# A change to a kernel

A Trainium2 kernel in Tile. Each change is traced through the code before it is run; then its result is given, and at the end why.

## The inputs

The reference program's inputs, by name, type and shape:

~~~text
x: float32 [4, 56, 56, 96]
L0_conv_norm_w: float32 [96]
L0_conv_norm_b: float32 [96]
L0_conv_in_w: float32 [384, 96]
L0_conv_out_w: float32 [96, 192]
L0_conv_ssm_dtw: float32 [4, 192, 12]
L0_conv_ssm_dtb: float32 [4, 192]
L0_conv_ssm_xw: float32 [4, 44, 192]
L0_conv_ssm_Alog: float32 [4, 192, 16]
L0_conv_ssm_D: float32 [4, 192]
L0_conv_dir_w: float32 [4]
L0_conv_norm2_w: float32 [96]
L0_conv_norm2_b: float32 [96]
L0_conv_ffn_w1: float32 [384, 96]
L0_conv_ffn_b1: float32 [384]
L0_conv_ffn_w2: float32 [96, 384]
L0_conv_ffn_b2: float32 [96]
L1_conv_dw_w: float32 [96, 1, 3, 3]
L1_conv_dw_b: float32 [96]
L1_conv_bn1_g: float32 [96]
L1_conv_bn1_b: float32 [96]
L1_conv_bn1_m: float32 [96]
L1_conv_bn1_v: float32 [96]
L1_conv_pw_w: float32 [96, 96]
L1_conv_pw_b: float32 [96]
L1_conv_bn2_g: float32 [96]
L1_conv_bn2_b: float32 [96]
L1_conv_bn2_m: float32 [96]
L1_conv_bn2_v: float32 [96]
L1_conv_ln_g: float32 [96]
L1_conv_ln_b: float32 [96]
L1_conv_in_proj_w: float32 [384, 96]
L1_conv_conv_w: float32 [192, 1, 3, 3]
L1_conv_conv_b: float32 [192]
L1_conv_x_proj_w: float32 [4, 38, 192]
L1_conv_dt_w: float32 [4, 192, 6]
L1_conv_dt_b: float32 [4, 192]
L1_conv_A_logs: float32 [768, 16]
L1_conv_Ds: float32 [768]
L1_conv_out_norm_g: float32 [192]
L1_conv_out_norm_b: float32 [192]
L1_conv_out_proj_w: float32 [96, 192]
L1_conv_fus_w: float32 [96, 192]
L1_conv_fus_b: float32 [96]
L1_conv_fus_ln_g: float32 [96]
L1_conv_fus_ln_b: float32 [96]
L2_attn_Wqkv: float32 [96, 288]
L2_attn_bqkv: float32 [288]
L2_attn_Wff: float32 [96, 96]
L2_attn_bff: float32 [96]
L2_ffn_W1: float32 [384, 96]
L2_ffn_b1: float32 [384]
L2_ffn_W2: float32 [96, 384]
L2_ffn_b2: float32 [96]
L3_attn_Wqkv: float32 [96, 288]
L3_attn_bqkv: float32 [288]
L3_attn_Wff: float32 [96, 96]
L3_attn_bff: float32 [96]
L3_ffn_W1: float32 [384, 96]
L3_ffn_b1: float32 [384]
L3_ffn_W2: float32 [96, 384]
L3_ffn_b2: float32 [96]
~~~

## The kernel

This version passes the check below. Parts that the changes do not touch are left out, as marked.

~~~python
from contextlib import ExitStack
from itertools import chain
import numpy as np
import concourse.bass as bass
import concourse.tile as tile
from concourse import mybir
from concourse._compat import with_exitstack
from concourse.masks import make_identity
F32 = mybir.dt.float32
F16 = mybir.dt.float16
BF16 = mybir.dt.bfloat16
F8 = mybir.dt.float8e5
# ... lines 13 to 16 left out
HS = 56
L = HS * HS
C = 96
DI = 192
NS = 16
NE = 2
NG = 3
NQ = 4
NT = 112
CW = 448
CR = CW // HS
NCW = L // CW
# ... lines 29 to 39 stand in the diff
    def __init__(self, rows):
        self.rows, self.parts, self.at, self.n = rows, [], {}, 0
    def add(self, name, a):
        a = np.asarray(a)
        a = a.reshape(a.shape[0], -1)
        if a.shape[0] < self.rows:
            a = np.concatenate([a, np.zeros((self.rows - a.shape[0], a.shape[1]), a.dtype)], 0)
        self.at[name] = (self.n, a.shape[1])
        self.parts.append(a)
        self.n += a.shape[1]
    def array(self):
        return np.ascontiguousarray(np.concatenate(self.parts, 1))
# ... lines 52 to 54 left out
def lay_out(i):
    i = {k: np.asarray(v) for k, v in i.items()}
    c96, c128, w96, w128, q96, q128 = Cols(C), Cols(128), Cols(C), Cols(128), Cols(C), Cols(128)
    p0, p1 = "L0_conv_", "L1_conv_"
    for n in ("norm_w", "norm_b", "norm2_w", "norm2_b", "ffn_b2"):
        c96.add("0" + n, i[p0 + n][:, None])
    for n in (
        "dw_b bn1_g bn1_b bn1_m bn1_v pw_b bn2_g bn2_b bn2_m bn2_v ln_g ln_b fus_b fus_ln_g fus_ln_b"
    ).split():
        c96.add("1" + n, i[p1 + n][:, None])
    c96.add("1dw_w", i[p1 + "dw_w"].reshape(C, 9))
    for l in "23":
        c96.add(l + "bq", i[f"L{l}_attn_bqkv"][:C, None])
        c96.add(l + "bff", i[f"L{l}_attn_bff"][:, None])
        c96.add(l + "b2", i[f"L{l}_ffn_b2"][:, None])
        c128.add(l + "b1", i[f"L{l}_ffn_b1"].reshape(3, 128).T)
# ... lines 71 to 80 left out
    wd = np.zeros((2, 4, 128, WD), np.float32)
    for l, (xw, dw, db, al, dd) in enumerate(scan):
        r = RANK[l]
        for k in range(4):
# ... lines 85 to 89 left out
            wt = np.zeros((128, C), np.float32)
            for e in range(NE):
                wt[64 * e + 32 : 64 * e + 32 + r] = dw[k].T[:, C * e : C * e + C]
            bias = np.zeros((128, NE), np.float32)
# ... lines 94 to 104 left out
    ):
        c128.add(n + "a", v[:128])
        c128.add(n + "b", v[128:])
    w96.add("0in", _in_blocks(i[p0 + "in_w"].T))
    w96.add("1in", _in_blocks(i[p1 + "in_proj_w"].T))
    w96.add("0w1", i[p0 + "ffn_w1"].T)
# ... lines 111 to 119 left out
    for l in "23":
        w96.add(l + "qkv", i[f"L{l}_attn_Wqkv"])
        w96.add(l + "ff", i[f"L{l}_attn_Wff"])
        q96.add(l + "w1", i[f"L{l}_ffn_W1"].T)
        q128.add(l + "w2", i[f"L{l}_ffn_W2"].T.reshape(3, 128, C).transpose(1, 0, 2))
    bqkv = np.stack([i[f"L{l}_attn_bqkv"] for l in "23"])
    cols = {"c96": c96, "c128": c128, "w96": w96, "w128": w128, "q96": q96, "q128": q128}
    arrays = {"x": np.ascontiguousarray(i["x"]).reshape(NB, L, C), "bqkv": bqkv, "wd": wd}
    arrays.update({k: v.array() for k, v in cols.items()})
    return arrays, {k: v.at for k, v in cols.items()}
class Net:
    def __init__(self, ctx, tc, aps, at, out):
        self.tc, self.nc, self.aps, self.at, self.out = tc, tc.nc, aps, at, out
        pool = lambda name, **kw: ctx.enter_context(tc.tile_pool(name=name, **kw))
        self.const = pool("const", bufs=1)
        self.big = pool("big", bufs=1)
        self.psum = pool("psum", bufs=1, space=bass.MemoryType.PSUM)
        self.dram = pool("dram", bufs=1, space=bass.MemoryType.DRAM)
        self.setup()
        self.dg = None
        self.U = [self.big.tile([C, L], F32, name=f"U{e}") for e in range(NE)]
        self.Y = [self.big.tile([C, L], F32, name=f"Y{e}") for e in range(NE)]
        self.sp = pool("scan", bufs=2)
        self.wp = pool("work", bufs=2)
        d = lambda name, *shape: [self.dram.tile(list(shape), F32, name=f"{name}{i}") for i in range(NB)]
# ... lines 145 to 151 stand in the diff
        a, n = self.at[group][name]
        return self.tiles[group][:, a : a + n]
    def fold(self, name, w, g=None):
        nc = self.nc
        n = w.shape[1]
        o = self.const.tile([C, n], F32, name=name)
        if g is not None:
            nc.vector.tensor_scalar_mul(o, w, g)
            w = o
        ps = self.ps()
        nc.tensor.matmul(ps[:C, :n], self.avg96, w, start=True, stop=True)
        nc.vector.tensor_tensor(o, w, ps[:C, :n], ALU.subtract)
        return o
    def fold_bias(self, name, w, b, extra=None):
        nc = self.nc
        o = self.const.tile([128, 3], F32, name=name)
        ps = self.ps()
        for m in range(3):
            nc.tensor.matmul(ps[:, m : m + 1], w[:, 128 * m : 128 * m + 128], b, start=True, stop=True)
        if extra is None:
# ... lines 172 to 175 left out
    def small(self, name, rows, cols, *terms):
        nc = self.nc
        o = self.const.tile([rows, cols], F32, name=name)
        ps = self.ps()
        for i, (a, b) in enumerate(terms):
            nc.tensor.matmul(ps[:rows, :cols], a, b, start=i == 0, stop=i == len(terms) - 1)
        nc.vector.tensor_copy(o, ps[:rows, :cols])
        return o
    def setup(self):
        nc, tc, const = self.nc, self.tc, self.const
        par = self.par
        self.tiles = {}
        for g in ("c96", "c128", "w128"):
            t = const.tile(list(self.aps[g].shape), F32, name=g)
            nc.scalar.dma_start(t, self.aps[g])
            self.tiles[g] = t
        self.qkv = const.tile([C + 1, 2, 3 * C], F32, name="qkv")
        for n in range(2):
            nc.scalar.dma_start(self.qkv[C : C + 1, n, :], self.aps["bqkv"][n : n + 1, :])
        self.ident = const.tile([128, 128], F32, name="ident")
# ... lines 196 to 204 left out
        self.avg96 = const.tile([C, C], F32, name="avg96")
        nc.vector.memset(self.avg96, 1.0 / C)
        self.cen96 = const.tile([C, C], F32, name="cen96")
        nc.vector.tensor_tensor(self.cen96, self.ident[:C, :C], self.avg96, ALU.subtract)
        self.avg192 = const.tile([128, 1], F32, name="avg192")
# ... lines 210 to 216 left out
        self.eps = {}
        for e in (1e-5, 1e-6):
            self.eps[e] = const.tile([128, 1], F32, name=f"eps{int(1e6 * e + 0.5)}")
# ... lines 220 to 239 left out
        self.cscale = const.tile([128, 4], F32, name="cscale")
        nc.vector.memset(self.cscale, 1.0)
        nc.vector.tensor_copy(self.cscale[:NS], w[:NS])
        self.skip = []
# ... lines 244 to 256 left out
        for n, bias in (("bn1", "1dw_b"), ("bn2", "1pw_b")):
# ... lines 258 to 261 left out
            nc.vector.tensor_tensor(s, s, par("c96", f"1{n}_g"), ALU.mult)
            nc.vector.tensor_tensor(t, par("c96", bias), par("c96", f"1{n}_m"), ALU.subtract)
            nc.vector.tensor_tensor(t, t, s, ALU.mult)
            nc.vector.tensor_tensor(t, t, par("c96", f"1{n}_b"), ALU.add)
            bn[n] = (s, t)
        self.bn1 = bn["bn1"]
        self.w1q = const.tile([C, 2, 3, 128], F8, name="w1q")
        self.w2q = const.tile([128, 2, 3, C], F8, name="w2q")
        self.b1q = const.tile([128, 2, 3], F32, name="b1q")
        self.b2q = const.tile([C, 2], F32, name="b2q")
        with tc.tile_pool(name="stage", bufs=1) as st:
# ... lines 273 to 278 left out
            for n, l in enumerate("23"):
                t = st.tile([128, 3], F8, name="b1s")
                nc.vector.tensor_copy(t, par("c128", l + "b1"), saturate=False)
                nc.vector.tensor_copy(self.b1q[:, n, :], t)
                t = st.tile([C, 1], F8, name="b2s")
                nc.vector.tensor_copy(t, par("c96", l + "b2"), saturate=False)
                nc.vector.tensor_copy(self.b2q[:, n : n + 1], t)
            t = st.tile(list(self.aps["w96"].shape), F32, name="w96")
            nc.scalar.dma_start(t, self.aps["w96"])
            self.tiles["w96"] = t
            c96 = lambda n: par("c96", n)
            self.in_w = [
                self.fold("in0", par("w96", "0in"), c96("0norm_w")),
                self.fold("in1", par("w96", "1in"), c96("1ln_g")),
            ]
            self.in_b = [
                self.fold_bias("inb0", par("w96", "0in"), c96("0norm_b")),
                self.fold_bias("inb1", par("w96", "1in"), c96("1ln_b")),
            ]
            self.w1 = self.fold("w1", par("w96", "0w1"), c96("0norm2_w"))
            self.b1 = self.fold_bias("b1", par("w96", "0w1"), c96("0norm2_b"), par("c128", "0b1"))
            self.wff = const.tile([C, 2, C], F32, name="wff")
            self.wqt = const.tile([C, 2, C], F32, name="wqt")
            for n, l in enumerate("23"):
                f = st.tile([C, 3 * C], F32, name="qkvf")
                w = par("w96", l + "qkv")
                ps = self.ps()
                nc.tensor.matmul(ps[:C, : 3 * C], self.avg96, w, start=True, stop=True)
                nc.vector.tensor_tensor(self.qkv[:C, n], w, ps[:C, : 3 * C], ALU.subtract)
                ps = self.ps()
                nc.tensor.transpose(ps[:C, :C], self.qkv[:C, n, :C], self.ident[:C, :C])
                nc.vector.tensor_copy(self.wqt[:, n], ps[:C, :C])
                nc.vector.tensor_copy(self.wff[:, n], par("w96", l + "ff"))
            s2, t2 = bn["bn2"]
            t = st.tile([C, C], F32, name="pws")
            nc.vector.tensor_scalar_mul(t, par("w96", "1pw"), s2)
            self.wc = self.small("wc", C, C, (t, par("w96", "1fa")))
            self.bf = self.small("bf", C, 1, (par("w96", "1fa"), t2))
            nc.vector.tensor_tensor(self.bf, self.bf, c96("1fus_b"), ALU.add)
            out = par("w96", "1out")
            self.wyg, self.wyb = [], []
            for n, s in (("a", slice(0, 128)), ("b", slice(128, DI))):
                rows = s.stop - s.start
                y = self.small("wy" + n, rows, C, (out[:, s], par("w96", "1fb")))
                for l, p in ((self.wyg, "1g"), (self.wyb, "1b")):
                    t = const.tile([rows, C], F32, name="w" + p + n)
                    nc.vector.tensor_scalar_mul(t, y, par("c128", p + n)[:rows])
                    l.append(t)
# ... lines 327 to 406 stand in the diff
        return ps
    def scans(self):
        nc, sp = self.nc, self.sp
        chunks = []
        for l in range(2):
            for i in range(NB):
                for n, (orient, rev) in enumerate(ORDER):
                    for step in range(NCS):
                        ch = Step()
                        ch.l, ch.i, ch.orient, ch.rev, ch.step = l, i, orient, rev, step
                        ch.k = 2 * orient + rev if l == 0 else orient + 2 * rev
                        ch.c = NCS - 1 - step if rev else step
# ... lines 419 to 440 stand in the diff
            b = self.spread_b(ch, q)
            v = sp.tile([128, NG, CS], F32, name="v", bufs=3)
            ahead = NQ * e + q not in OWN
            if ahead:
                nc.gpsimd.tensor_tensor(v[:, 2], ch.du[e][:, 2], ch.cb[q][:, 1], ALU.mult)
            return b, v, ahead
        nxt = begin(0)
        das = [decay(0, g) for g in range(NG)]
# ... lines 449 to 480 stand in the diff
                if g == 2 and ch.step < NCS - 1:
# ... lines 482 to 497 stand in the diff
            self.y = self.psum.tile([128, 512], F32, tag="y", name="y", bufs=1)[:, :CS]
        for n, g in enumerate((0, 1, 2, 2)):
            nc.tensor.matmul(
                self.y[32 * n : 32 * n + 32], self.four, hc[:, g], start=q == 0 or n == 3, stop=n == 3,
# ... lines 502 to 524 stand in the diff
        blocks = [slice(q * NT, (q + 1) * NT) for q in range(4)]
# ... lines 526 to 560 stand in the diff
        return t
    def diagonals(self, *weights):
        t = self.wp.tile([128, 9, 192], F32, name="dg", bufs=1)
        out, n = [], 0
        for w in weights:
            p = w.shape[0]
# ... lines 567 to 572 stand in the diff
    def conv(self, diag, win, lo, *parts):
        taps = [4, 0, 1, 2, 3, 5, 6, 7, 8]
        for n, tap in enumerate(taps):
            dy, dx = tap // 3 - 1, tap % 3 - 1
            x0, x1 = max(0, -dx), min(HS, HS - dx)
            for ps, r0, rows in parts:
                o = ps.rearrange("p (a b) -> p a b", b=HS)
                a, e = max(r0, -dy), min(r0 + rows, HS - dy)
                self.nc.tensor.matmul(
# ... lines 582 to 589 stand in the diff
        self.nc.sync.dma_start(
# ... lines 591 to 617 stand in the diff
        w2 = par("w128", "0w2").rearrange("p (m c) -> p m c", m=3)
        def part(c):
            s = slice(c * CW, (c + 1) * CW)
# ... lines 621 to 774 stand in the diff
                    return
# ... lines 776 to 809 stand in the diff
        else:
            nc.vector.tensor_tensor(self.g, self.g, ps, ALU.add)
    def attention(self, n):
        nc = self.nc
        m = C + 1
        def step(rows, *terms):
            ps = self.ps()[:rows, :C]
            nc.tensor.matmul(ps, *terms, start=True, stop=True)
# ... lines 818 to 872 stand in the diff
    shape, dtype = inputs["x"].shape, inputs["x"].dtype
    data, at = lay_out(inputs)
    nc = _bacc.Bacc("TRN2", target_bir_lowering=False, num_devices=1)
    arrays, aps = {}, {}
    for name, a in data.items():
        arrays[f"in_{name}_dram"] = a
        aps[name] = nc.dram_tensor(
            f"in_{name}_dram", a.shape, mybir.dt.from_np(a.dtype), kind="ExternalInput"
        ).ap()
    out = nc.dram_tensor("out_0_dram", (NB, L, C), mybir.dt.from_np(dtype), kind="ExternalOutput").ap()
    with tile.TileContext(nc) as tc:
        tile_net(tc, aps, at, out)
    r = _run(nc, [arrays], core_ids=[0])
    return r.results[0]["out_0_dram"].reshape(shape)
~~~

## The check

Each version is built for the chip and then run in the instruction-level simulator with its race detector on. The run must end, and the outputs must be finite and agree with the reference within bounds. A version can fail by a data race, a semaphore race, a deadlock, NaN or inf, wrong values, a read of memory that it has not written, or a refusal by the build. The simulator fills memory that was never written with NaN and refuses most reads of bytes that still belong to an earlier tile. Tile gives a tile its slot at its first write; tiles of one tag take their slots in the order in which the code first writes them, while other ready work may be reordered; a deadlock over slots is found when the kernel is built.

## Change 1, to the kernel above

~~~diff
--- before.py
+++ after.py
@@ -29,11 +29,13 @@
 CS = 448
 NCS = L // CS
 RANK = (12, 6)
-NW = 10
-NWIN = 2
-UNITS = 4 * NCS * NE * NG * NQ
-OWN = (5, 6)
-LAST = NE * NG * NQ
+NW = 13
+NWIN = 3
+OWN = (4, 5)
+FULL = 4 * NCS * NE * NQ - 13
+TURNS = (150, 150, 150, 150, 150, 220, 220, 220)
+BANKS = 2
+DEPTH = 3
 ORDER = ((0, 0), (0, 1), (1, 0), (1, 1))
 WD = NE * 128 + C + NE + NE * NQ * NG
 class Cols:
@@ -145,7 +147,7 @@
         self.xd, self.xrd = d("x", C, L), d("xr", C, L)
         self.ud, self.zd, self.yd, self.md = d("u", DI, L), d("z", DI, L), d("y", DI, L), d("m", DI, L)
     def ps(self):
-        return self.psum.tile([128, 512], F32, tag="ps", name="ps", bufs=3)
+        return self.psum.tile([128, 512], F32, tag="ps", name="ps", bufs=BANKS)
     def w(self, rows=128):
         return self.wp.tile([128, CW], F32, tag="w", name="w", bufs=NW)[:rows]
     def par(self, group, name):
@@ -327,80 +329,118 @@
     def in_order(self, a, orient, lo, n):
         a = a.rearrange("p (h w) -> p w h" if orient else "p (h w) -> p h w", w=HS)
         return a[:, lo // HS : (lo + n) // HS, :]
+    def pp(self):
+        return self.psum.tile([128, 512], F32, tag="pp", name="pp", bufs=1)[:, :CS]
     def project_step(self, ch):
+        ch.ps = self.pp()
+        for e in range(NE):
+            self.nc.tensor.matmul(
+                ch.ps.rearrange("p (a b) -> p a b", b=HS), ch.par.wx[:, e],
+                self.in_order(self.U[e], ch.orient, ch.c * CS, CS), start=e == 0, stop=e == NE - 1,
+            )
+    def parameters(self, ch):
         nc, sp = self.nc, self.sp
-        l, i, k = ch.l, ch.i, ch.k
         if ch.first:
             for n in range(4):
                 a = slice(n * L // 4, (n + 1) * L // 4)
                 for e in range(NE):
-                    nc.sync.dma_start(self.U[e][:, a], self.ud[i][C * e : C * e + C, a])
+                    nc.sync.dma_start(self.U[e][:, a], self.ud[ch.i][C * e : C * e + C, a])
         if ch.step == 0:
+            self.p = p = Step()
             wd = sp.tile([128, WD], F32, name="wd")
-            nc.sync.dma_start(wd, self.aps["wd"][l, k])
+            nc.sync.dma_start(wd, self.aps["wd"][ch.l, ch.k])
             a = NE * 128
-            self.wx = wd[:C, :a].rearrange("p (e m) -> p e m", e=NE)
-            self.wt = wd[:, a : a + C]
+            p.wx = wd[:C, :a].rearrange("p (e m) -> p e m", e=NE)
+            p.wt = wd[:, a : a + C]
             a += C
-            self.dtb = wd[:C, a : a + NE]
-            na = sp.tile([128, NE, NQ, NG], F32, name="na")
-            nc.scalar.activation(na.rearrange("p e q g -> p (e q g)"), wd[:, a + NE :], AF.Exp)
-            nc.gpsimd.tensor_scalar_mul(na, na, -1.0)
-            self.na = na
-            self.carry = sp.tile([128, NE, NQ, NG], F32, name="carry")
-        ch.na, ch.carry, ch.wt, ch.dtb = self.na, self.carry, self.wt, self.dtb
-        ps = self.ps()[:, :CS]
-        for e in range(NE):
-            nc.tensor.matmul(
-                ps.rearrange("p (a b) -> p a b", b=HS), self.wx[:, e],
-                self.in_order(self.U[e], ch.orient, ch.c * CS, CS), start=e == 0, stop=e == NE - 1,
-            )
+            p.dtb = wd[:C, a : a + NE]
+            p.alog = wd[:, a + NE :]
+            p.na = sp.tile([128, NE, NQ, NG], F32, name="na")
+            p.carry = sp.tile([128, NE, NQ, NG], F32, name="carry")
+        ch.par = self.p
+    def rows(self, ch):
+        nc, sp, p = self.nc, self.sp, ch.par
+        if ch.step == 0:
+            na = p.na.rearrange("p e q g -> p (e q g)")
+            nc.scalar.activation(na, p.alog, AF.Exp)
+            nc.vector.tensor_scalar_mul(na, na, -1.0)
         ch.cf = sp.tile([128, CS], F32, name="cf")
-        if l == 0:
-            nc.scalar.activation(ch.cf, ps, AF.Copy, scale=self.cscale[:, k : k + 1])
+        if ch.l == 0:
+            nc.scalar.activation(ch.cf, ch.ps, AF.Copy, scale=self.cscale[:, ch.k : ch.k + 1])
         else:
-            nc.scalar.copy(ch.cf, ps)
+            nc.scalar.copy(ch.cf, ch.ps)
+    def step_sizes(self, ch):
+        nc = self.nc
         ch.cd = self.dram.tile([2 * NS, CS], F32, tag="cd", name="cd", bufs=3)
         nc.sync.dma_start(ch.cd, ch.cf[: 2 * NS])
-    def step_sizes(self, ch):
-        nc, sp = self.nc, self.sp
-        r = RANK[ch.l]
-        ch.dtc, ch.dd = [], []
-        ps = [self.ps()[:C, :CS] for e in range(NE)]
+        self.step_size(ch, 0)
+    def step_size(self, ch, e):
+        rows = slice(64 * e + 32, 64 * e + 32 + RANK[ch.l])
+        ch.ps = self.pp()[:C]
+        self.nc.tensor.matmul(ch.ps, ch.par.wt[rows], ch.cf[rows], start=True, stop=True)
+    def softplus(self, ch):
         for e in range(NE):
-            rows = slice(64 * e + 32, 64 * e + 32 + r)
-            nc.tensor.matmul(ps[e], ch.wt[rows], ch.cf[rows], start=True, stop=True)
-        for e in range(NE):
-            dt = sp.tile([C, CS], F32, name="dtc")
-            nc.scalar.activation(dt, ps[e], AF.Softplus, bias=ch.dtb[:, e : e + 1])
-            d = self.dram.tile([2, C, CS], F32, tag="dd", name="dd", bufs=4)
-            nc.sync.dma_start(d[0], dt)
+            if e:
+                self.step_size(ch, e)
+            dt = self.sp.tile([C, CS], F32, name="dtc")
+            self.nc.scalar.activation(dt, ch.ps, AF.Softplus, bias=ch.par.dtb[:, e : e + 1])
             ch.dtc.append(dt)
-            ch.dd.append(d)
     def times_u(self, ch, e):
-        nc = self.nc
         du = self.sp.tile([C, CS], F32, name="duc")
-        nc.gpsimd.tensor_tensor(
+        self.nc.gpsimd.tensor_tensor(
             du.rearrange("p (a b) -> p a b", b=HS),
             ch.dtc[e].rearrange("p (a b) -> p a b", b=HS),
             self.in_order(self.U[e], ch.orient, ch.c * CS, CS),
             ALU.mult,
         )
-        nc.sync.dma_start(ch.dd[e][1], du)
-    def spread(self, ch, e):
-        for n, l in ((0, ch.dt), (1, ch.du)):
-            t = self.sp.tile([128, NG, CS], F32, name="dt" if n == 0 else "du")
-            for s in range(4):
-                self.nc.sync.dma_start(
-                    t[32 * s : 32 * s + 32], ch.dd[e][n].rearrange("(g d) t -> d g t", d=32)
-                )
-            l.append(t)
+        ch.duc.append(du)
+    def park(self, l, t):
+        d = self.dram.tile([C, CS], F32, tag="dd", name="dd", bufs=8)
+        self.nc.sync.dma_start(d, t)
+        l.append(d)
+    def spread(self, l, d, name):
+        t = self.sp.tile([128, NG, CS], F32, name=name)
+        for s in range(4):
+            self.nc.sync.dma_start(t[32 * s : 32 * s + 32], d.rearrange("(g d) t -> d g t", d=32))
+        l.append(t)
     def fetch(self, ch, q):
         t = self.sp.tile([128, 2, CS], F32, name="cb", bufs=6)
         rows = ch.cd.rearrange("(k n) t -> n k t", k=2)
         for s in range(4):
             self.nc.sync.dma_start(t[32 * s : 32 * s + 32], rows[q + 4 * s].partition_broadcast(32))
         ch.cb.append(t)
+    def prepare(self, ch, follow, r):
+        if r == 0:
+            self.spread(ch.du, ch.dud[1], "du")
+            self.spread(ch.dt, ch.dtd[1], "dt")
+            self.fetch(ch, 3)
+        if follow is None:
+            return
+        if r == 0:
+            self.rows(follow)
+        elif r == 1:
+            self.step_sizes(follow)
+        elif r == 2:
+            self.softplus(follow)
+        elif r == 3:
+            self.times_u(follow, 0)
+            for e in range(NE):
+                self.park(follow.dtd, follow.dtc[e])
+        elif r == 4:
+            self.times_u(follow, 1)
+            self.park(follow.dud, follow.duc[0])
+            self.spread(follow.dt, follow.dtd[0], "dt")
+        elif r == 5:
+            self.park(follow.dud, follow.duc[1])
+            self.spread(follow.du, follow.dud[0], "du")
+        if r > 4:
+            self.fetch(follow, r - 5)
+    def prepare_ahead(self, far, r):
+        if far is not None:
+            if r == 5:
+                self.parameters(far)
+            elif r == 7:
+                self.project_step(far)
     def spread_b(self, ch, q):
         ps = self.psum.tile([128, 512], F32, tag="b", name="b", bufs=1)[:, :CS]
         self.nc.tensor.matmul(ps, self.sel[:, q], ch.cf, start=True, stop=True)
@@ -419,22 +459,23 @@
                         ch.first = n == 0 and step == 0
                         ch.skip = n == 0
                         ch.last = n == 3 and step == NCS - 1
-                        ch.dt, ch.du, ch.cb = [], [], []
+                        for n_ in ("dt", "du", "cb", "dtc", "duc", "dtd", "dud"):
+                            setattr(ch, n_, [])
                         chunks.append(ch)
-        ch = chunks[0]
-        self.project_step(ch)
-        self.step_sizes(ch)
-        self.times_u(ch, 0)
-        self.spread(ch, 0)
-        self.times_u(ch, 1)
-        for q in range(3):
-            self.fetch(ch, q)
+        first, second = chunks[:2]
+        self.parameters(first)
+        self.project_step(first)
+        for r in range(8):
+            self.prepare(Step(), first, r) if r else self.rows(first)
+        self.parameters(second)
+        self.project_step(second)
         rounds = [(ch, e, q) for ch in chunks for e in range(NE) for q in range(NQ)]
         nexts = dict(zip(chunks, chunks[1:]))
+        afters = dict(zip(chunks, chunks[2:]))
         def decay(n, g):
             ch, e, q = rounds[n]
             da = self.psum.tile([128, 512], F32, tag="da", name="da", bufs=3)[:, :CS]
-            nc.scalar.activation(da, ch.dt[e][:, g], AF.Exp, scale=ch.na[:, e, q, g : g + 1])
+            nc.scalar.activation(da, ch.dt[e][:, g], AF.Exp, scale=ch.par.na[:, e, q, g : g + 1])
             return da
         def begin(n):
             ch, e, q = rounds[n]
@@ -449,32 +490,24 @@
         late = None
         for n, (ch, e, q) in enumerate(rounds):
             r = NQ * e + q
-            follow = nexts.get(ch)
-            if r == 0:
-                self.spread(ch, 1)
-                self.fetch(ch, 3)
-            if follow is not None:
-                if r == 3:
-                    self.project_step(follow)
-                elif r == 4:
-                    self.step_sizes(follow)
-                    self.times_u(follow, 0)
-                elif r == 5:
-                    self.spread(follow, 0)
-                    self.times_u(follow, 1)
-                if r > 4:
-                    self.fetch(follow, r - 5)
             way = slice(None, None, -1) if ch.rev else slice(None)
             end = 0 if ch.rev else CS - 1
             b, v, ahead = nxt
-            at = ch.carry[:, e, q]
+            at = ch.par.carry[:, e, q]
             for g in range(2 if ahead else 3):
                 nc.vector.tensor_tensor(v[:, g], ch.du[e][:, g], b, ALU.mult)
             more = n + 1 < len(rounds)
             if more:
                 nxt = begin(n + 1)
+            self.prepare(ch, nexts.get(ch), r)
+            yield "C", n, r
+            self.prepare_ahead(afters.get(ch), r)
+            if late is not None and late[2] == 0 and n > 1:
+                self.keep_sums(*rounds[n - 2])
             for g in range(NG):
                 da, das[g] = das[g], None
+                if g == 2:
+                    yield "F", n, r
                 nc.vector.tensor_tensor_scan(
                     v[:, g, way], da[:, way], v[:, g, way], at[:, g : g + 1] if ch.step else 0.0, ALU.mult, ALU.add
                 )
@@ -482,16 +515,14 @@
                     nc.scalar.copy(at.unsqueeze(2), v[:, :, end : end + 1])
                 if more:
                     das[g] = decay(n + 1, g)
-                if g < 2:
-                    yield ch
             hc = sp.tile([128, NG, CS], F32, name="hc")
             nc.gpsimd.tensor_tensor(hc, v, ch.cb[q][:, 0].unsqueeze(1).to_broadcast([128, NG, CS]), ALU.mult)
             if late is not None:
                 self.add_up(*late)
             late = (ch, e, q, hc)
-            yield ch
         self.add_up(*late)
-        yield None
+        self.keep_sums(ch, e, q)
+        yield "C", len(rounds), 0
     def add_up(self, ch, e, q, hc):
         nc = self.nc
         if q == 0:
@@ -502,23 +533,22 @@
             )
         if q < NQ - 1:
             return
+        o = self.y[:C].rearrange("p (a b) -> p a b", b=HS)
+        a, w = (self.U[e], self.skip[ch.l][:, e]) if ch.skip else (self.Y[e], self.ident[:C, :C])
+        nc.tensor.matmul(o, w, self.in_order(a, ch.orient, ch.c * CS, CS), start=False, stop=True)
+    def keep_sums(self, ch, e, q):
         y = self.in_order(self.Y[e], ch.orient, ch.c * CS, CS)
-        o = self.y[:C].rearrange("p (a b) -> p a b", b=HS)
-        if ch.skip:
-            u = self.in_order(self.U[e], ch.orient, ch.c * CS, CS)
-            nc.tensor.matmul(o, self.skip[ch.l][:, e], u, start=False, stop=True)
-        else:
-            nc.tensor.matmul(o, self.ident[:C, :C], y, start=False, stop=True)
-        nc.scalar.copy(y, o)
+        self.nc.scalar.copy(y, self.y[:C].rearrange("p (a b) -> p a b", b=HS))
         if ch.last:
-            nc.sync.dma_start(self.yd[ch.i][C * e : C * e + C], self.Y[e])
+            self.nc.sync.dma_start(self.yd[ch.i][C * e : C * e + C], self.Y[e])
     def factor(self, x):
-        nc = self.nc
-        xc = self.ps()
-        nc.tensor.matmul(xc[:C, :CW], self.cen96, x, start=True, stop=True)
-        sq = self.w(C)
-        nc.scalar.activation(sq, xc[:C, :CW], AF.Square)
-        return sq, xc[:C, :CW]
+        xc = self.ps()[:C, :CW]
+        self.nc.tensor.matmul(xc, self.cen96, x, start=True, stop=True)
+        return xc
+    def squares(self, xc):
+        sq = self.w(xc.shape[0])
+        self.nc.scalar.activation(sq, xc, AF.Square)
+        return sq
     def spread_factor(self, eps, *terms):
         nc = self.nc
         ps = self.ps()
@@ -526,35 +556,51 @@
         for q, b in enumerate(blocks):
             for n, (sq, avg) in enumerate(terms):
                 nc.tensor.matmul(ps[:NT, q : q + 1], sq[:, b], avg, start=n == 0, stop=n == len(terms) - 1)
-        rs = self.wp.tile([NT, 4], F32, name="rs", bufs=2)
+        yield "F0"
+        rs = self.wp.tile([NT, 4], F32, name="rs", bufs=6)
         nc.scalar.activation(rs, ps[:NT, :4], AF.Identity, bias=self.eps[eps][:NT])
         nc.gpsimd.tensor_tensor(rs, rs, self.power[:NT], ALU.pow)
+        yield "C1"
         ps = self.ps()[:C, :CW]
         for q, b in enumerate(blocks):
             nc.tensor.matmul(
                 ps[:, b], rs[:, q : q + 1].to_broadcast([NT, C]), self.ident[:NT, :NT], start=True, stop=True
             )
         return ps
+    def normed(self, eps, x, held, out=None):
+        xc = self.factor(x)
+        yield "F0"
+        sq = self.squares(xc)
+        yield "C1"
+        f = yield from self.spread_factor(eps, (sq, self.avg96[:, :1]))
+        yield f"C{held}"
+        out = self.w(C) if out is None else out
+        self.nc.vector.tensor_tensor(out, x, f, ALU.mult)
+        return out
     def project(self, l, i, xr, s):
         nc = self.nc
         b = self.in_b[l]
         d = (self.ud, self.md)[l][i]
-        tiles = []
-        for m in range(3):
-            ps = self.ps()[:, :CW]
-            nc.tensor.matmul(ps, self.in_w[l][:, 128 * m : 128 * m + 128], xr, start=True, stop=True)
-            t = self.w()
-            if m == 0:
-                nc.scalar.activation(t, ps, AF.Identity, bias=b[:, 0:1])
-                nc.sync.dma_start(d[:128, s], t)
-            elif m == 1:
-                nc.scalar.activation(t, ps, AF.Silu, bias=b[:, 1:2])
-                nc.sync.dma_start(self.zd[i][:128, s], t)
-            else:
-                nc.scalar.activation(t[64:], ps[64:], AF.Silu, bias=b[64:, 2:3])
-                nc.sync.dma_start(self.zd[i][128:, s], t[64:])
-                nc.scalar.activation(t[:64], ps[:64], AF.Identity, bias=b[:64, 2:3])
-                nc.sync.dma_start(d[128:, s], t[:64])
+        yield "C2"
+        ps = []
+        for m in (1, 2):
+            ps.append(self.ps()[:, :CW])
+            nc.tensor.matmul(ps[-1], self.in_w[l][:, 128 * m : 128 * m + 128], xr, start=True, stop=True)
+        yield "C1"
+        t = [self.w(), self.w()]
+        nc.scalar.activation(t[0], ps[0], AF.Silu, bias=b[:, 1:2])
+        nc.scalar.activation(t[1][64:], ps[1][64:], AF.Silu, bias=b[64:, 2:3])
+        nc.scalar.activation(t[1][:64], ps[1][:64], AF.Identity, bias=b[:64, 2:3])
+        p = self.ps()[:, :CW]
+        nc.tensor.matmul(p, self.in_w[l][:, :128], xr, start=True, stop=True)
+        yield "F0"
+        nc.sync.dma_start(self.zd[i][:128, s], t[0])
+        nc.sync.dma_start(self.zd[i][128:, s], t[1][64:])
+        nc.sync.dma_start(d[128:, s], t[1][:64])
+        t = self.w()
+        nc.scalar.activation(t, p, AF.Identity, bias=b[:, 0:1])
+        yield "C0"
+        nc.sync.dma_start(d[:128, s], t)
     def get(self, d, rows, s):
         t = self.w(rows)
         self.nc.sync.dma_start(t, d[:, s])
@@ -567,6 +613,7 @@
             d = t[:p, :, n : n + p]
             for tap in range(9):
                 self.nc.gpsimd.tensor_scalar_mul(d[:, tap], self.ident[:p, :p], w[:, tap : tap + 1])
+                yield "F0"
             out.append(d)
             n += p
         return out
@@ -582,8 +629,8 @@
                     o[:, a - r0 : e - r0, x0:x1], diag[:, tap], win[:, a + dy - lo : e + dy - lo, x0 + dx : x1 + dx],
                     start=n == 0, stop=n == 8,
                 )
-            if n % 3 == 2:
-                yield
+            if n % 2 and n < 8:
+                yield "C1"
     def window(self, d, rows, c):
         lo, hi = max(0, CR * c - 1), min(HS, CR * c + CR + 1)
         t = self.wp.tile([128, CR + 2, HS], F32, name="win", bufs=NWIN)[:rows]
@@ -591,27 +638,38 @@
             t[:, : hi - lo].rearrange("p a b -> p (a b)"), d[:, lo * HS : hi * HS]
         )
         return t, lo
+    def overlap(self, part, n, depth):
+        live, c = [], 0
+        while live or c < n:
+            if self.slot == "C" and c < n and len(live) < depth:
+                live.append([part(c), "C0", 0])
+                c += 1
+            for g in list(live):
+                new = int(g[1][1:])
+                if g[1][0] == self.slot and sum(h[2] for h in live) - g[2] + new <= BANKS:
+                    g[1], g[2] = next(g[0], None), new
+                    if g[1] is None:
+                        live.remove(g)
+            yield
     def load(self, i):
         nc = self.nc
         def part(c):
             s = slice(c * CW, (c + 1) * CW)
             t = self.w(NT)[:, : 4 * C].rearrange("q (t c) -> q t c", t=4)
             nc.sync.dma_start(t, self.aps["x"][i, s].rearrange("(t q) c -> q t c", q=NT))
+            yield "C0"
+            yield "C1"
             ps = self.ps()[:C, :CW]
             for q in range(4):
                 nc.tensor.transpose(ps[:, q * NT : (q + 1) * NT], t[:, q, :], self.ident[:NT, :NT])
+            yield "F0"
             x = self.w(C)
             nc.scalar.copy(x, ps)
+            yield "C1"
             nc.sync.dma_start(self.xd[i][:, s], x)
-            yield
-            sq, _ = self.factor(x)
-            yield
-            f = self.spread_factor(1e-6, (sq, self.avg96[:, :1]))
-            xr = self.w(C)
-            nc.vector.tensor_tensor(xr, x, f, ALU.mult)
-            yield
-            self.project(0, i, xr, s)
-        yield from overlap(part, NCW)
+            xr = yield from self.normed(1e-6, x, 0)
+            yield from self.project(0, i, xr, s)
+        yield from self.overlap(part, NCW, DEPTH)
     def middle(self, i):
         nc = self.nc
         par = self.par
@@ -621,154 +679,191 @@
             d, z = self.yd[i], self.zd[i]
             ya, yb, za, zb = self.get(d[:128], 128, s), self.get(d[128:], 64, s), self.get(z[:128], 128, s), self.get(z[128:], 64, s)
             x = self.get(self.xd[i], C, s)
+            yield "C0"
+            yield "C1"
             nc.vector.tensor_tensor(ya, ya, za, ALU.mult)
             nc.vector.tensor_tensor(yb, yb, zb, ALU.mult)
-            yield
             ps = self.ps()[:C, :CW]
             nc.tensor.matmul(ps, par("w128", "0outa"), ya, start=True, stop=False)
             nc.tensor.matmul(ps, par("w128", "0outb")[:64], yb, start=False, stop=True)
+            yield "C1"
             nc.vector.tensor_tensor(x, x, ps, ALU.add)
-            yield
-            sq, _ = self.factor(x)
-            yield
-            f = self.spread_factor(1e-6, (sq, self.avg96[:, :1]))
-            xr = self.w(C)
-            nc.vector.tensor_tensor(xr, x, f, ALU.mult)
-            yield
-            g = []
-            for m in range(3):
-                ps = self.ps()[:, :CW]
-                nc.tensor.matmul(ps, self.w1[:, m * 128 : (m + 1) * 128], xr, start=True, stop=True)
+            xr = yield from self.normed(1e-6, x, 1)
+            g, ps = [], [self.ps()[:, :CW]]
+            nc.tensor.matmul(ps[0], self.w1[:, :128], xr, start=True, stop=True)
+            yield "C0"
+            g.append(self.w())
+            nc.scalar.activation(g[0], ps[0], AF.Gelu, bias=self.b1[:, :1])
+            yield "C2"
+            for m in (1, 2):
+                ps.append(self.ps()[:, :CW])
+                nc.tensor.matmul(ps[m], self.w1[:, m * 128 : (m + 1) * 128], xr, start=True, stop=True)
+            yield "C0"
+            for m in (1, 2):
                 g.append(self.w())
-                nc.scalar.activation(g[m], ps, AF.Gelu, bias=self.b1[:, m : m + 1])
-            yield
+                nc.scalar.activation(g[m], ps[m], AF.Gelu, bias=self.b1[:, m : m + 1])
+            yield "C1"
             ps = self.ps()[:C, :CW]
             for m in range(3):
                 nc.tensor.matmul(ps, w2[:, m, :], g[m], start=m == 0, stop=m == 2)
+            yield "C1"
             nc.vector.scalar_tensor_tensor(x, ps, par("c96", "0ffn_b2"), x, ALU.add, ALU.add)
             nc.sync.dma_start(self.xd[i][:, s], x)
-            yield
-            sq, _ = self.factor(x)
-            yield
-            f = self.spread_factor(1e-5, (sq, self.avg96[:, :1]))
-            xr = self.w(C)
-            nc.vector.tensor_tensor(xr, x, f, ALU.mult)
-            yield
-            self.project(1, i, xr, s)
-        yield from overlap(part, NCW)
+            xr = yield from self.normed(1e-5, x, 0)
+            yield from self.project(1, i, xr, s)
+        yield from self.overlap(part, NCW, DEPTH)
         if self.dg is None:
-            self.dg = self.diagonals(par("c128", "1conv_wa"), par("c128", "1conv_wb")[:64])
+            yield from self.run(self.diagonals(par("c128", "1conv_wa"), par("c128", "1conv_wb")[:64]))
+            self.dg = self.got
         dga, dgb = self.dg
         def convolve(c):
             s = slice(c * CW, (c + 1) * CW)
             wa, lo = self.window(self.md[i][:128], 128, c)
             wb, _ = self.window(self.md[i][128:], 64, c)
+            yield "C0"
+            yield "C1"
             ps = self.ps()[:, :CW]
             yield from self.conv(dga, wa, lo, (ps, c * CR, CR))
+            yield "C1"
             t = self.w()
             nc.scalar.activation(t, ps, AF.Silu, bias=par("c128", "1conv_ba"))
-            nc.sync.dma_start(self.ud[i][:128, s], t)
             ps = self.ps()
-            t = self.w(64)
             o = [ps[64 * h : 64 * h + 64, : CW // 2] for h in range(2)]
             yield from self.conv(dgb, wb, lo, *[(o[h], c * CR + h * CR // 2, CR // 2) for h in range(2)])
+            nc.sync.dma_start(self.ud[i][:128, s], t)
+            yield "C0"
+            t = self.w(64)
             for h in range(2):
                 nc.scalar.activation(
                     t[:, h * CW // 2 : (h + 1) * CW // 2], o[h], AF.Silu, bias=par("c128", "1conv_bb")[:64]
                 )
+            yield "C0"
             nc.sync.dma_start(self.ud[i][128:, s], t)
-        yield from overlap(convolve, NCW, 1)
+        yield from self.overlap(convolve, NCW, 2)
+    def run(self, part):
+        def whole(_):
+            yield "C1"
+            self.got = yield from part
+        yield from self.overlap(whole, 1, 1)
     def tail(self, i):
         nc = self.nc
         par = self.par
         if len(self.dg) > 1:
-            self.dg = self.diagonals(par("c96", "1dw_w"))
+            yield from self.run(self.diagonals(par("c96", "1dw_w")))
+            self.dg = self.got
         (dgx,) = self.dg
         def part(c):
             s = slice(c * CW, (c + 1) * CW)
             d, z = self.yd[i], self.zd[i]
-            ya, yb, za, zb = self.get(d[:128], 128, s), self.get(d[128:], 64, s), self.get(z[:128], 128, s), self.get(z[128:], 64, s)
-            pa, pb = self.ps()[:, :CW], self.ps()[:64, :CW]
+            za, zb = self.get(z[:128], 128, s), self.get(z[128:], 64, s)
+            win, lo = self.window(self.xd[i], C, c)
+            yield "C0"
+            yield "C1"
+            ps = self.ps()[:C, :CW]
+            yield from self.conv(dgx, win, lo, (ps, c * CR, CR))
+            ya, yb = self.get(d[:128], 128, s), self.get(d[128:], 64, s)
+            yield "F0"
+            fo = self.w(C)
+            nc.scalar.activation(fo, ps, AF.Relu, bias=self.bn1[1], scale=self.bn1[0])
+            yield "C1"
+            ps = self.ps()[:C, :CW]
+            nc.tensor.matmul(ps, self.wc, fo, start=True, stop=False)
+            nc.tensor.matmul(ps, self.wyb[0], za, start=False, stop=False)
+            nc.tensor.matmul(ps, self.wyb[1], zb, start=False, stop=True)
+            yield "F0"
+            nc.scalar.activation(fo, ps, AF.Identity, bias=self.bf)
+            yield "C1"
+            pa = self.ps()[:, :CW]
             nc.tensor.matmul(pa, self.cen192, ya, start=True, stop=False)
             nc.tensor.matmul(pa, self.neg192[:64], yb, start=False, stop=True)
+            yield "F1"
+            sa = self.squares(pa)
+            yield "C1"
+            nc.vector.tensor_tensor(za, za, pa, ALU.mult)
+            pb = self.ps()[:64, :CW]
             nc.tensor.matmul(pb, self.neg192[:, :64], ya, start=True, stop=False)
             nc.tensor.matmul(pb, self.cen192[:64, :64], yb, start=False, stop=True)
-            nc.scalar.activation(ya, pa, AF.Square)
+            yield "F1"
             nc.scalar.activation(yb, pb, AF.Square)
-            aa, ab = self.w(), self.w(64)
-            nc.vector.tensor_tensor(aa, za, pa, ALU.mult)
-            nc.vector.tensor_tensor(ab, zb, pb, ALU.mult)
-            yield
-            f = self.spread_factor(1e-5, (ya, self.avg192), (yb, self.avg192[:64]))
+            yield "C1"
+            nc.vector.tensor_tensor(zb, zb, pb, ALU.mult)
+            f = yield from self.spread_factor(1e-5, (sa, self.avg192), (yb, self.avg192[:64]))
+            yield "F0"
             rs = self.w(C)
             nc.scalar.copy(rs, f)
+            yield "C1"
             ps = self.ps()[:C, :CW]
-            nc.tensor.matmul(ps, self.wyg[0], aa, start=True, stop=False)
-            nc.tensor.matmul(ps, self.wyg[1], ab, start=False, stop=True)
-            fo = self.w(C)
-            nc.vector.tensor_tensor(fo, rs, ps, ALU.mult)
-            yield
-            win, lo = self.window(self.xd[i], C, c)
-            ps = self.ps()[:C, :CW]
-            yield from self.conv(dgx, win, lo, (ps, c * CR, CR))
-            co = self.w(C)
-            nc.scalar.activation(co, ps, AF.Relu, bias=self.bn1[1], scale=self.bn1[0])
-            ps = self.ps()[:C, :CW]
-            nc.tensor.matmul(ps, self.wc, co, start=True, stop=False)
-            nc.tensor.matmul(ps, self.wyb[0], za, start=False, stop=False)
-            nc.tensor.matmul(ps, self.wyb[1], zb, start=False, stop=True)
-            nc.vector.scalar_tensor_tensor(fo, ps, self.bf, fo, ALU.add, ALU.add)
-            yield
-            sq, xc = self.factor(fo)
+            nc.tensor.matmul(ps, self.wyg[0], za, start=True, stop=False)
+            nc.tensor.matmul(ps, self.wyg[1], zb, start=False, stop=True)
+            yield "C1"
+            nc.vector.tensor_tensor(rs, rs, ps, ALU.mult)
+            nc.vector.tensor_tensor(fo, fo, rs, ALU.add)
+            xc = self.factor(fo)
+            yield "F0"
+            sq = self.squares(xc)
             nc.scalar.activation(fo, xc, AF.Copy, scale=par("c96", "1fus_ln_g"))
-            yield
-            f = self.spread_factor(1e-5, (sq, self.avg96[:, :1]))
+            yield "C1"
+            f = yield from self.spread_factor(1e-5, (sq, self.avg96[:, :1]))
+            yield "C1"
             nc.vector.tensor_tensor(fo, fo, f, ALU.mult)
             x = self.w(C)
             r = c * CR - lo
             nc.vector.scalar_tensor_tensor(
                 x, fo, par("c96", "1fus_ln_b"), win[:, r : r + CR].rearrange("p a b -> p (a b)"), ALU.add, ALU.add
             )
-            yield
             nc.sync.dma_start(self.md[i][:C, s], x)
             yield from self.gram(0, i, c, x, s)
-        yield from overlap(part, NCW)
+        yield from self.overlap(part, NCW, DEPTH)
         for n in range(2):
-            wq, bq = self.attention(n)
-            yield
+            yield from self.run(self.attention(n))
+            wq, bq = self.got
             def ffn(c):
                 s = slice(c * CW, (c + 1) * CW)
                 d = self.md[i][:C]
                 x, xr = self.get(d, C, s), self.get(self.xrd[i], C, s)
+                yield "C0"
+                yield "C1"
                 ps = self.ps()[:C, :CW]
                 nc.tensor.matmul(ps, wq, xr, start=True, stop=True)
+                yield "C1"
                 nc.vector.scalar_tensor_tensor(x, ps, bq, x, ALU.add, ALU.add)
-                yield
-                sq, xc = self.factor(x)
+                xc = self.factor(x)
+                yield "F0"
+                sq = self.squares(xc)
                 xs = self.w(C)
                 nc.scalar.copy(xs, xc)
-                yield
-                f = self.spread_factor(1e-5, (sq, self.avg96[:, :1]))
-                xq = self.wp.tile([C, CW], F8, name="xq", bufs=1)
+                yield "C1"
+                f = yield from self.spread_factor(1e-5, (sq, self.avg96[:, :1]))
+                yield "C1"
+                xq = self.wp.tile([C, CW], F8, name="xq", bufs=DEPTH)
                 nc.vector.tensor_tensor(xq, xs, f, ALU.mult, saturate=False)
-                yield
-                hq = self.wp.tile([128, 3, CW], F8, name="hq", bufs=1)
+                h = self.wp.tile([128, 3, CW], F16, name="h", bufs=2)
+                ps = self.ps()[:, :CW]
+                nc.tensor.matmul(ps, self.w1q[:, n, 0, :], xq, start=True, stop=True)
+                yield "F0"
+                nc.scalar.copy(h[:, 0], ps)
+                yield "C2"
+                ps = []
+                for m in (1, 2):
+                    ps.append(self.ps()[:, :CW])
+                    nc.tensor.matmul(ps[-1], self.w1q[:, n, m, :], xq, start=True, stop=True)
+                yield "F0"
+                for m in (1, 2):
+                    nc.scalar.copy(h[:, m], ps[m - 1])
+                yield "C1"
+                hq = self.wp.tile([128, 3, CW], F8, name="hq", bufs=2)
                 for m in range(3):
-                    ps = self.ps()[:, :CW]
-                    nc.tensor.matmul(ps, self.w1q[:, n, m, :], xq, start=True, stop=True)
-                    h = self.wp.tile([128, CW], F16, name="h", bufs=1)
-                    nc.scalar.copy(h, ps)
-                    nc.vector.tensor_scalar(h, h, self.b1q[:, n, m : m + 1], 0.0, ALU.add, ALU.max)
-                    nc.vector.tensor_copy(hq[:, m], h, saturate=False)
-                yield
+                    nc.vector.tensor_scalar(h[:, m], h[:, m], self.b1q[:, n, m : m + 1], 0.0, ALU.add, ALU.max)
+                nc.vector.tensor_copy(hq, h, saturate=False)
                 ps = self.ps()[:C, :CW]
                 for m in range(3):
                     nc.tensor.matmul(ps, self.w2q[:, n, m, :], hq[:, m], start=m == 0, stop=m == 2)
-                y = self.wp.tile([128, CW], F16, name="h", bufs=1)[:C]
+                yield "F0"
+                y = self.wp.tile([C, CW], F16, name="yq", bufs=2)
                 nc.scalar.copy(y, ps)
+                yield "C1"
                 nc.vector.tensor_scalar(y, y, self.b2q[:, n : n + 1], None, ALU.add)
                 nc.vector.tensor_tensor(x, x, y, ALU.add)
-                yield
                 if n == 0:
                     nc.sync.dma_start(d[:, s], x)
                     yield from self.gram(1, i, c, x, s)
@@ -776,34 +871,34 @@
                 ps = self.ps()
                 for q in range(4):
                     nc.tensor.transpose(ps[:NT, q * C : (q + 1) * C], x[:, q * NT : (q + 1) * NT], self.ident[:C, :C])
+                yield "F0"
                 o = self.w()
                 nc.scalar.copy(o[:NT, : 4 * C], ps[:NT, : 4 * C])
+                yield "C0"
                 nc.sync.dma_start(
                     self.out[i, s].rearrange("(t q) c -> q t c", q=NT),
                     o[:NT, : 4 * C].rearrange("q (t c) -> q t c", t=4),
                 )
-            yield from overlap(ffn, NCW)
+            yield from self.overlap(ffn, NCW, DEPTH)
     def gram(self, n, i, c, x, s):
         nc = self.nc
-        sq, _ = self.factor(x)
-        yield
-        f = self.spread_factor(1e-5, (sq, self.avg96[:, :1]))
-        xr = self.wp.tile([C + 1, CW], F32, name="xra", bufs=1)
-        nc.gpsimd.memset(xr[C : C + 1], 1.0)
-        nc.vector.tensor_tensor(xr[:C], x, f, ALU.mult)
+        xr = self.wp.tile([C + 1, CW], F32, name="xra", bufs=DEPTH)
+        nc.vector.memset(xr[C : C + 1], 1.0)
+        yield from self.normed(1e-5, x, 1, xr[:C])
         nc.sync.dma_start(self.xrd[i][:, s], xr[:C])
-        yield
         m = C + 1
         ps = self.ps()
         for q in range(4):
             nc.tensor.transpose(ps[:NT, q * m : (q + 1) * m], xr[:, q * NT : (q + 1) * NT], self.ident[:m, :m])
+        yield "F0"
         t = self.w()
         nc.scalar.copy(t[:NT, : 4 * m], ps[:NT, : 4 * m])
-        yield
+        yield "C1"
         ps = self.ps()[:m, :m]
         for q in range(4):
             a = t[:NT, q * m : (q + 1) * m]
             nc.tensor.matmul(ps, a, a, start=q == 0, stop=q == 3)
+        yield "C0"
         if c == 0:
             self.g = self.wp.tile([m, m], F32, name="gram", bufs=2)
             nc.vector.tensor_copy(self.g, ps)
@@ -818,55 +913,59 @@
             o = self.wp.tile([m, C], F32, tag="at", name="at", bufs=2)[:rows]
             return ps, o
         ps, gv = step(m, self.g, self.qkv[:, n, 2 * C :])
+        yield "C1"
         nc.vector.tensor_copy(gv, ps)
         ps, kv = step(C, gv, self.qkv[:, n, C : 2 * C])
+        yield "C1"
         nc.vector.tensor_tensor(kv, ps, self.mask.rearrange("p a b -> p (a b)"), ALU.mult)
         ps, p = step(C, kv, self.wff[:, n])
+        yield "C1"
         nc.vector.tensor_copy(p, ps)
         l = "23"[n]
         ps = self.ps()[:C, :1]
         nc.tensor.matmul(ps, p, self.par("c96", l + "bq"), start=True, stop=True)
+        yield "C1"
         bq = self.wp.tile([C, 1], F32, name="bq", bufs=2)
         nc.vector.tensor_tensor(bq, ps, self.par("c96", l + "bff"), ALU.add)
         ps, _ = step(C, self.wqt[:, n], p)
+        yield "C0"
         wq = self.wp.tile([C, C], F32, name="wq", bufs=2)
         nc.vector.tensor_copy(wq, ps)
         return wq, bq
 class Step:
     pass
-def overlap(part, n, depth=2):
-    live, done, c = [], object(), 0
-    while live or c < n:
-        if c < n and len(live) < depth:
-            live.append(part(c))
-            c += 1
-        for g in list(live):
-            if next(g, done) is done:
-                live.remove(g)
-            yield
 @with_exitstack
 def tile_net(ctx: ExitStack, tc: tile.TileContext, aps, at, out):
     net = Net(ctx, tc, aps, at, out)
-    for _ in net.load(0):
-        pass
+    def alone(stage):
+        net.slot = "C"
+        for _ in stage:
+            net.slot = "CF"[net.slot == "C"]
+    alone(net.load(0))
     beside = [
         [net.load(1), net.load(2), net.load(3)], [net.middle(0)], [net.middle(1)], [net.middle(2)], [net.middle(3)],
         [net.tail(0)], [net.tail(1)], [net.tail(2)],
     ]
-    lengths = [120] + 4 * [125] + 3 * [275]
-    rest = iter(())
-    for n, ch in enumerate(net.scans()):
-        p, u = divmod(n, UNITS)
-        if u == 1 and p < len(beside):
-            rest, taken = chain(*beside[p]), 0
-        if u >= 1:
-            due = lengths[min(p, 7)] * u // (UNITS - LAST)
-            if u >= UNITS - LAST:
-                due = 10**6
-            while taken < due and next(rest, rest) is not rest:
+    rounds = 4 * NCS * NE * NQ
+    E = mybir.EngineType
+    with tc.manual_schedule(engines={E.PE, E.Activation, E.DVE, E.Pool}):
+        rest = iter(())
+        for slot, n, r in net.scans():
+            p, u = divmod(n, rounds)
+            net.slot = slot
+            if slot == "C" and u == 1 and p < 8:
+                rest, taken = chain(*beside[p]), 0
+            if u < 1 or p == 8:
+                continue
+            if slot == "F":
+                next(rest, None)
+            elif (r != 2 or p > 4) and taken * FULL <= TURNS[p] * u:
                 taken += 1
-    for _ in net.tail(3):
-        pass
+                next(rest, None)
+            if u == FULL and slot == "F":
+                for _ in rest:
+                    net.slot = "CF"[net.slot == "C"]
+    alone(net.tail(3))
 def kernel(**inputs):
     import concourse.bacc as _bacc
     from concourse.bass_utils import run_bass_kernel_spmd as _run
~~~

### Trace

1. The diff, hunk by hunk.
 - Constants: NW 10 to 13, NWIN 2 to 3, OWN moves, and FULL, TURNS, BANKS=2, DEPTH=3 are new.
 - `ps`: tag "ps" goes from 3 slots to BANKS.
 - Scan preparation: new PSUM tag "pp" (1 slot). `project_step` is split into `parameters`, `project_step` and `rows`. "dd" becomes [C, CS] with bufs=8. `prepare` and `prepare_ahead` are new.
 - `scans`: a two-chunk prologue, yields tagged "C"/"F", and a delayed `keep_sums`.
 - `add_up`: the copy out of `y` and the DMA to `yd` move into `keep_sums`.
 - `factor`, `squares`, `spread_factor`, `normed`, `project`, `diagonals`, `conv`: turned into slot-tagged pieces.
 - `overlap`: now a method that counts held banks.
 - `load`, `middle`, `tail`, `gram`, `attention`: recut with new tile lifetimes in tags "w", "win", "xq", "h", "hq", "yq", "xra".
 - `tile_net`: a manual schedule of PE, Activation, DVE and Pool, with side work placed by n and u.

2. PSUM space. The tags are ps 2, pp 1, b 1, da 3, y 1, which makes 8. The Trainium skill's PSUM page gives 8 banks of 2 KiB per partition, and [128, 512] F32 is one bank. The old count was 3+3+1+1 = 8. This closes.

3. Does one "pp" slot suffice? `project_step(far)` writes it at r=7. `rows(follow)` reads it at the next r=0. `step_size(ch, 0)` writes at r=1. `softplus` at r=2 reads that tile, then writes and reads the e=1 tile. Each writer follows the previous reader in code order, and the prologue has the same sequence with `rows(first)` ahead of r=1. It closes.

4. Is U overwritten early? `parameters(far)` at r=5 loads a new image when far is two chunks ahead. `follow` is then the last chunk of the old image. Its projection ran at the previous r=7, and its `times_u` calls ran at r=3 and r=4 of this chunk. The skip matmul reads U only for `n == 0` in ORDER, not in the last direction. U is free when the load is traced.

5. Is `ud` ready for that load? `rounds` = 4·7·2·4 = 224 and FULL = 211. Chunk 26 reaches r=5 at u = 26·8+5 = 213. The remaining side work is drained in slot "F" of u=211, which is earlier. This closes.

6. DRAM tag "dd" with bufs=8: a chunk parks dtd[0], dtd[1], dud[0], dud[1], four in all. The e=1 pair is spread at r=0 of its own chunk, before the next chunk parks at r=3. "cd" is fetched up to r=0 of its own chunk. Both close.

7. Operand legality of moved work: `nc.vector.tensor_scalar_mul(na, na, -1.0)` is in SBUF, and the memset of xra row 96 moves from Pool to VectorE at a 32-aligned start. Pool still handles `rs` in SBUF, not PSUM. No new GpSimd operand lies in PSUM. `hq` is converted in one copy after all three parts of `h` are written. These close.

8. Tag "w" in `middle`, with depth 3 and 13 slots. The first piece of a part takes 5 tiles. Part 0 takes them on its first C turn, part 1 on the next, part 2 on the third. On that third turn part 0 is advanced first, and its product and matmuls release ya, yb, za, zb before part 2's loads are traced. The live count is 1+5+5 = 11. In `tail`, a part peaks at 6 (za, zb, ya, yb, fo, sa), the one behind at 5, and the third is generally held at 2 by the BANKS test, since the two ahead hold a bank each. That is 13. No cycle is shown, though this count is tight.

9. When are the last sums of a phase stored? The old `add_up` copied `y` and sent `yd` at once. The new code does it in `keep_sums`:
 `yield "C", n, r`
 `self.prepare_ahead(afters.get(ch), r)`
 `if late is not None and late[2] == 0 and n > 1: self.keep_sums(*rounds[n - 2])`
 Small trip: at n=5, `late` is round 4 with q=0, so round 3 is kept. First end of a phase: rounds 0 to 223 are scan (l=0, i=0). Round 219 (e=0, q=3, last chunk) is kept at n=221, which sends rows 0..95 of yd[0]. Round 223 (e=1, q=3) has its final matmuls traced by `add_up` at the end of round 224. It is kept only at n=225, after that round's "C" yield. In this phase that call alone sends rows 96..191 of yd[0].

10. Who reads yd[0] first? `tile_net` receives ("C", 225, 1): `divmod(225, 224)` gives p=1, u=1. The lines `if slot == "C" and u == 1 and p < 8: rest, taken = chain(*beside[p]), 0` select `net.middle(0)`. The same pass continues: u is not below 1, slot is "C", r=1 satisfies `r != 2`, and 0·211 <= 150·1 holds, so `next(rest, None)` runs at once.

11. Does that step really reach a read of yd? `middle` enters `self.overlap(part, NCW, DEPTH)`. The slot is "C", so `live.append([part(c), "C0", 0])`. In the same pass `g[1][0] == self.slot` and 0 <= BANKS, so `next(g[0], None)` runs part 0 up to its first yield. Before that yield stand `self.get(d[:128], 128, s)` and `self.get(d[128:], 64, s)` with `d = self.yd[i]`. They read rows 0..127 and 128..191, columns 0..447, of yd[0]. Control returns to `scans` only afterwards, and only then does `keep_sums` trace the write of rows 96..191.

12. Could Tile order the write first anyway? Dependencies come from traced accesses. The read is traced first, so the later write gets a write-after-read edge and must wait for the read. The manual schedule cannot reverse this. Could something else have filled those rows? The only writer of `yd` is the DMA in `keep_sums` with `ch.last`, and rows 96..191 of image 0 have had no write. The tile itself has had a write, since rows 0..95 were sent at n=221. Rows 96..191 at columns 0..447 are never-written DRAM.

13. Later cases: p=2..4 repeat this for yd[1..3]. At p=5 each part of `tail(0)` starts with `za, zb` and a window and takes ya, yb after the convolution, so that phase is late enough. The fault is therefore specific to `middle`, on part 0 of each image. It also shows what the delay of two rounds costs: a start at u=1 is one piece too early.

14. Consequence of the early read: ya rows 96..127 and yb hold the NaN fill. They would enter `tensor_tensor(ya, ya, za)` and the "0outa"/"0outb" matmuls, spoiling x for the first 448 positions. The read of unwritten memory comes first, the NaN after it.

15. Weighing. The certain fault, independent of schedule, is the read of yd[0] rows 96..191 before its first write, at n=225. NaN on the way is the same fault seen later. A slot deadlock at build time over "w" in `tail` is possible but not shown, with the count closing at 13. No race arises, because the read and the write are ordered, only in the wrong direction. The forecast is a failure by a read of memory never written, with NaN as the next likely form.

Verdict before the run: it reads memory that it has not written, or goes out of bounds (chance of passing: 7 in 100).

### Result

The version produced NaN or inf.

~~~text
NonfiniteError: y0_278 has 14336 nan elements, 25%
~~~

## Trying a fix

Steps 9 to 11 found this fault: `y0_278` is `yd[0]`, and 14336 = 32 * 448 is rows 96..127 of the 128 by 448 read `self.get(d[:128], 128, s)`, 25%. The repair must trace `keep_sums` before `yield "C", n, r`; this leaves the side work's turns unchanged.

~~~diff
--- before.py
+++ after.py
@@ -501,8 +501,8 @@
                 nxt = begin(n + 1)
             self.prepare(ch, nexts.get(ch), r)
+            if late is not None and late[2] == 0 and n > 1:
+                self.keep_sums(*rounds[n - 2])
             yield "C", n, r
             self.prepare_ahead(afters.get(ch), r)
-            if late is not None and late[2] == 0 and n > 1:
-                self.keep_sums(*rounds[n - 2])
             for g in range(NG):
                 da, das[g] = das[g], None
~~~

At n=225 the copy and the DMA into rows 96..191 of `yd[0]` are now traced before `middle(0)` reads them, and likewise for the later images. The sums' last matmul precedes the copy, and `add_up` takes the next `y` tile afterwards, so its one slot closes. No tile or bank is added. The chief risk is a second fault hidden so far. Chance of passing: 80 in 100.

The patched version passed the check.

The run confirms that tracing `keep_sums` ahead of the yield cures the fault, and that the slots still suffice; the patched version was not run on a chip. It gives up the place of the ScalarE copy behind the side work's C step, while the delayed sums stay. "The repair must trace" is too strong: moving both `u == 1` and `u < 1` in `tile_net` one round later also puts the read after the store.

## Why change 1 failed

The deciding rule comes from the trace order of the code together with the check's NaN fill: Tile's dependencies follow the traced order, so a read traced before the first write of its bytes never waits for that write.

The older kernel also chained at u=1, but `due` was 125·u//648, which stays 0 until u=6, after `add_up` had stored the sums.

A chip would be harmed: it would compute with stale DRAM bytes.

The trace in hindsight. The trace found the cause, but its stated form of failure missed. Steps 9 to 12 decided it.

Step 14, "The read of unwritten memory comes first, the NaN after it", and step 15, which ranks "a read of memory never written" first with NaN as the "next likely form", are false as to what is reported. The run reported no refusal of the DRAM read; the non-finite check stopped on the tile that was read.

Step 8's tail count of 13 rested on a guess, "generally held at 2". The patched version keeps the same tiles, the same 13 slots and the same turns of the side work, and it built, so the doubt about a slot deadlock is settled. The other counts, 224, 211, 213, 219 and 225, recompute correctly.

To carry over. When a store is delayed by some rounds and side work is started from a yield, compare the trace position of each load with that of the stores of the bytes it reads. If an F32 load covers never-written DRAM, expect NaN in it under this check, and match the NaN count to the missing rows.
